# A change to a kernel

A Trainium2 kernel in raw Bass. Each change is traced through the code before it is run; then its result is given, and at the end why.

## The inputs

The reference program's inputs, by name, type and shape:

~~~text
x: float32 [16, 56, 256]
ctx_1024: float32 [16, 1500, 128]
mask_BxS2_bf1: bool [16, 1500]
L0_xattn_Wq: float32 [256, 2048]
L0_xattn_Wk: float32 [128, 1024]
L0_xattn_Wv: float32 [128, 1024]
L0_xattn_Wo: float32 [2048, 256]
L0_ffn_factors: float32 [8, 256, 256]
L0_ffn_bias: float32 [256]
L1_xattn_Wq: float32 [256, 2048]
L1_xattn_Wk: float32 [128, 2048]
L1_xattn_Wv: float32 [128, 2048]
L1_xattn_Wo: float32 [2048, 256]
L1_xattn_gq: float32 [128]
L1_xattn_gk: float32 [128]
L1_ffn_w_router: float32 [256, 16]
L1_ffn_we1: float32 [16, 256, 128]
L1_ffn_we3: float32 [16, 256, 128]
L1_ffn_we2: float32 [16, 128, 256]
L1_ffn_ws1: float32 [256, 512]
L1_ffn_ws3: float32 [256, 512]
L1_ffn_ws2: float32 [512, 256]
~~~

## The kernel

This version passes the check below. Parts that the changes do not touch are left out, as marked.

~~~python
import collections
import itertools
from collections import namedtuple
from contextlib import ExitStack
import concourse.bass as bass
from concourse import mybir
F32 = mybir.dt.float32
F32R = mybir.dt.float32r
BF16 = mybir.dt.bfloat16
U8 = mybir.dt.uint8
ALU = mybir.AluOpType
ACT = mybir.ActivationFunctionType
AX = mybir.AxisListType
B, QS, D = 16, 56, 256
S, C = 1500, 128
H, HD, G0 = 16, 128, 8
KT, NT = 125, 12
QW, HALF = H * QS, H * QS // 2
TT, NTT = 112, 8
KC = D // 128
# ... lines 21 to 36 left out
def plan():
    made = collections.Counter()
    def add(kind, b):
# ... lines 40 to 58 left out
ORDER = [("S", 0, 0), ("S", 0, 1), ("S", 1, 0), ("S", 1, 1), ("D", 0, 0), ("D", 0, 1), ("-", 0, 0)]
ORDER += [("S", t, half) for t in range(2, NT) for half in range(2)]
assert len(ORDER) % 3 == 0
def need(eng, sem, value):
    if isinstance(value, int) and value <= 0:
        return
    eng.wait_ge(sem, value)
def layer_norm_vector(dve, m, s):
# ... lines 67 to 72 left out
    dve.tensor_scalar(m.vareps[:, :], m.meanvar[:, :, 1], LN_EPS, None, ALU.add).then_inc(s.ln_var, 1)
    dve.wait_ge(s.ln_std, 1)
    dve.reciprocal(m.rstd[:, :], m.std[:, :]).then_inc(s.ln_rstd, 1)
    dve.wait_ge(s.ln_rstd, 1)
    for j in range(NTT):
        dve.tensor_scalar(m.xn[:, j, :], m.x[:, j, :], m.meanvar[:, j, 0:1], m.rstd[:, j:j + 1],
                          ALU.subtract, ALU.mult).then_inc(s.xn, 1)
def layer_norm_scalar(act, m, s):
    act.wait_ge(s.ln_var, 1)
    act.activation(m.std[:, :], m.vareps[:, :], ACT.Sqrt).then_inc(s.ln_std, 1)
# ... lines 83 to 93 left out
PRE_RING = [job for job in PRE if job[0] not in "MT"]
PRE_SIDE = [job for job in PRE if job[0] in "MT"]
NPRE = 5
def copied_by(job):
    kind, half, i = job
# ... lines 99 to 101 left out
def before_attention(nc, m, a, tag, sem):
    s = semaphores(sem, tag, LN_SEMAPHORES + ["ld_x", "ld_mask", "ld_const", "ld_ident", "ld_w0", "ld_wq0", "ld_wq1", "ld_wq2", "ld_wq3", "ld_w1", "ld_land", "ld_nat", "const", "ready",
                 "on_act", "on_dve", "f_hi", "g_hi", "x_hi", "mcount", "ctx_hi", "q_hi", "ctx_lo", "kept",
                 "side_pe", "side_dve"])
    with ExitStack() as ctx:
        sb = lambda n, sh, dt: ctx.enter_context(nc.sbuf_tensor(f"{tag}_{n}", sh, dt))
        bk = [ctx.enter_context(nc.psum_tensor(f"{tag}_bk{i}", [128, 512], F32)) for i in range(NPRE)]
# ... lines 109 to 114 left out
        xn = lambda j: xn_most[:, j, :] if j < 6 else xn_rest[:, j - 6, :]
# ... lines 116 to 119 left out
        vareps, std, rstd = sb("vareps", [TT, NTT], F32), sb("std", [TT, NTT], F32), sb("rstd", [TT, NTT], F32)
# ... lines 121 to 132 left out
        def _(sp):
# ... lines 134 to 142 left out
            sp.wait_ge(s.ready, 8)
# ... lines 144 to 151 left out
        def _(act):
            def root(half):
                four = slice(4 * half, 4 * half + 4)
                act.wait_ge(s.ln_var, half + 1)
                act.activation(std[:, four], vareps[:, four], ACT.Sqrt).then_inc(s.ln_std, 1)
            for job in PRE_RING:
# ... lines 158 to 163 left out
                if job == ("q", 0, 6):
                    act.wait_ge(s.ld_land, 16)
                    act.activation(m.chi0[:, :], m.land[:, :], ACT.Copy).then_inc(s.ctx_hi, 1)
                if job == ("q", 1, 0):
                    act.wait_ge(s.on_act, copied(("q", 0, 14)))
                    act.wait_ge(s.on_dve, copied(("q", 0, 15)))
                    act.activation(m.qhi0[:, :], q_first, ACT.Copy).then_inc(s.q_hi, 1)
                if job == ("q", 1, 5):
                    act.wait_ge(s.ld_nat, 16)
                    act.wait_ge(s.ready, PRE_RING.index(("turn", 1, 1)) + 1)
                    act.activation(m.xq[:, :, :].bitcast(F32R), nat[:, :, :], ACT.Copy).then_inc(s.kept, 1)
                if kind == "fold":
                    act.wait_ge(s.ready, n)
                    act.activation(pair(fold_hi, i), bank[:, :], ACT.Copy, scale=SCALE).then_inc(s.f_hi, 1)
                elif kind == "gram":
                    act.wait_ge(s.ready, n)
                    act.activation(m.norm_hi[:, 512 * i:512 * i + 512], bank[:, :], ACT.Copy).then_inc(s.g_hi, 1)
                elif kind == "turn":
                    act.wait_ge(s.ready, n)
                    act.activation(xhi[:, i, half_of(half)], bank[:, 0:HALF], ACT.Copy).then_inc(s.x_hi, 1)
                elif kind == "q" and copied_by(job) == "act":
                    act.wait_ge(s.ready, n)
                    act.activation(q_rows(half, i), bank[:, 0:HALF].rearrange("p (b q) -> p b q", q=QS), ACT.Copy).then_inc(s.on_act, 1)
        @block.gpsimd
        def _(pool):
            for i in range(NLOW):
                pool.wait_ge(s.ctx_hi, 1)
                cols = slice(S // NLOW * i, S // NLOW * (i + 1))
                pool.tensor_tensor(m.clo0[:, cols], m.land[:, cols], m.chi0[:, cols].bitcast(F32), ALU.subtract).then_inc(s.ctx_lo, 1)
            pool.wait_ge(s.q_hi, 1)
            pool.tensor_tensor(m.qlo0[:, :], q_first, m.qhi0[:, :].bitcast(F32), ALU.subtract).then_inc(s.kept, 1)
        @block.vector
        def _(dve):
            def norm_sums(half):
# ... lines 198 to 203 left out
                four = slice(4 * half, 4 * half + 4)
                dve.wait_ge(s.ln_aggr, 4 * half + 4)
                dve.tensor_scalar(vareps[:, four], meanvar[:, four, 1], LN_EPS, None, ALU.add).then_inc(s.ln_var, 1)
            def norm_rows(half):
                four = slice(4 * half, 4 * half + 4)
                dve.wait_ge(s.ln_std, half + 1)
                dve.reciprocal(rstd[:, four], std[:, four]).then_inc(s.ln_rstd, 1)
                dve.wait_ge(s.ln_rstd, half + 1)
                for j in range(4 * half, 4 * half + 4):
                    dve.tensor_scalar(xn(j), m.x[:, j, :], meanvar[:, j, 0:1], rstd[:, j:j + 1],
                                      ALU.subtract, ALU.mult).then_inc(s.xn, 1)
            def side_job(job):
# ... lines 216 to 218 left out
                if kind == "M":
                    t, cols = i // 2, half_of(i % 2)
                    bias = m.mask_bias[:, 0, t:t + 1]
                    if t == 0:
                        dve.wait_ge(s.const, 4)
                        dve.tensor_scalar(m.top[:, cols], bank[0:KT, 0:HALF], bias, None, ALU.add).then_inc(s.side_dve, 1)
                    else:
                        dve.wait_ge(s.side_dve, n - 1)
                        dve.scalar_tensor_tensor(m.top[:, cols], bank[0:KT, 0:HALF], bias, m.top[:, cols], ALU.add, ALU.max).then_inc(s.side_dve, 1)
# ... lines 228 to 240 left out
            for job in PRE:
# ... lines 242 to 257 left out
                if job == ("gram", 0, 1):
                    dve.wait_ge(s.ld_mask, 16)
                    dve.tensor_scalar(m.mask_bias[:, :, :], masku[:, :, :], MASKED, -MASKED, ALU.mult, ALU.add).then_inc(s.const, 1)
                    dve.tensor_copy(maskf[:, :, :], masku[:, :, :]).then_inc(s.mcount, 1)
                    dve.wait_ge(s.mcount, 1)
                    dve.tensor_reduce(msum[:, :], maskf[:, :, :], AX.X, ALU.add).then_inc(s.mcount, 1)
                if copied_by(job) != "dve":
                    continue
                dve.wait_ge(s.ready, n)
                if kind == "fold":
                    dve.wait_ge(s.f_hi, i + 1)
                    dve.scalar_tensor_tensor(pair(fold_lo, i), bank[:, :], SCALE, pair(fold_hi, i).bitcast(F32),
                                             ALU.mult, ALU.subtract).then_inc(s.on_dve, 1)
                elif kind == "gram":
                    dve.wait_ge(s.g_hi, i + 1)
                    cols = slice(512 * i, 512 * i + 512)
                    dve.tensor_tensor(m.norm_lo[:, cols], bank[:, :], m.norm_hi[:, cols].bitcast(F32),
                                      ALU.subtract).then_inc(s.on_dve, 1)
                elif kind == "valid":
                    dve.tensor_scalar(m.valid[:, :], bank[:, 0:B], 1.0, None, ALU.min).then_inc(s.on_dve, 1)
                elif kind == "turn":
                    dve.wait_ge(s.x_hi, 2 * half + i + 1)
                    dve.tensor_tensor(xlo[:, i, half_of(half)], bank[:, 0:HALF], xhi[:, i, half_of(half)].bitcast(F32),
                                      ALU.subtract).then_inc(s.on_dve, 1)
# ... lines 282 to 284 left out
        def _(pe):
# ... lines 286 to 302 left out
            for job in PRE:
# ... lines 304 to 309 left out
                if n >= NPRE:
                    old = PRE_RING[n - NPRE]
                    pe.wait_ge(s.on_act if copied_by(old) == "act" else s.on_dve, copied(old))
# ... lines 313 to 328 left out
                elif kind == "turn":
                    pe.wait_ge(s.ld_ident, 16)
                    pe.wait_ge(s.xn, 4 * half + 4)
# ... lines 332 to 342 left out
                last.then_inc(s.ready, 1)
# ... lines 344 to 350 left out
def first_attention(nc, m, a, tag, sem):
# ... lines 352 to 356 left out
    with ExitStack() as ctx:
        sb = lambda n, sh, dt: ctx.enter_context(nc.sbuf_tensor(f"{tag}_{n}", sh, dt))
# ... lines 359 to 380 left out
        def wait_bank(pe, b, kind, t, half):
            at = ORDER.index((kind, t, half)) - 3
            while True:
                if at < 0:
                    b, at = b - 1, at + len(ORDER)
# ... lines 386 to 417 left out
        def _(act):
            def query_high(b):
                need(act, s.scores, 2 * NT * (b - 1))
                act.activation(qhi[b % 2][:, :], m.qs[:, b, :, :].rearrange("p h q -> p (h q)"), ACT.Copy).then_inc(s.q_hi, 1)
            def context_high(b, part):
# ... lines 423 to 427 left out
                act.activation(chi[b % 2][:, cols], land[:, cols], ACT.Copy).then_inc(s.ctx_hi, 1)
            def nat_high(b):
                act.wait_ge((s.ld_nat0, s.ld_nat1)[b % 2], 16 * ((b + 1) // 2))
                act.wait_ge(s.side_dve, number(last_of(b - 1, "NA"), "MTNA"))
                act.activation(xq[:, :, :].bitcast(F32R), nat[b % 2][:, :, :], ACT.Copy).then_inc(s.nat_hi, 1)
# ... lines 433 to 441 left out
            def norms_out(b):
                act.wait_ge(s.sum_dve, NBLK * (b + 1))
                act.wait_ge(s.sum_act, NBLK_A * (b + 1))
                act.activation(m.rk[:, b, :, :], msq[:, :, :], ACT.Copy, bias=RMS_EPS, scale=1.0 / HD).then_inc(s.rk_pre, 1)
            def exp(b, t):
# ... lines 447 to 451 left out
                for i in range(2):
                    act.wait_ge(s.scores, 2 * (NT * b + t) + i + 1)
                    act.activation(P[t % NP][:, HALF * i:HALF * i + HALF], bank_of("S", t, i)[0:KT, 0:HALF], ACT.Exp,
                                   bias=m.mask_bias[:, b, t:t + 1]).then_inc(s.probs, 1)
            def values_out(b):
                act.wait_ge(s.pv, NT * b + NT)
                dst = m.qs[:, b, :, :].rearrange("p (a h) q -> p a (h q)", a=2)
                act.activation(dst, psO[:, :, 0:HALF], ACT.Copy, scale=m.valid[:, b:b + 1]).then_inc(s.o_raw, 1)
            def sums_out(b, half):
                act.wait_ge(s.den, 2 * b + half + 1)
                need(act, s.o_done, 2 * b)
                act.activation(den[:, half, :], bank_of("D", 0, half)[:, 0:HALF], ACT.Copy).then_inc(s.den_out, 1)
# ... lines 464 to 467 left out
            for b in range(B):
                for t in range(NT):
# ... lines 470 to 481 left out
                    for n in STEP_JOBS[b, t]:
                        if JOBS[n].kind == "A":
                            add_up(n)
                        if JOBS[n].kind == "V":
                            i = JOBS[n].i
                            act.wait_ge(s.side_pe, n + 1)
                            act.activation(m.vo[:, 2 * i:2 * i + 2, :], side[n % 3][:, :], ACT.Copy).then_inc(s.side_act, 1)
# ... lines 489 to 495 left out
        def _(pool):
            def context_low(b, i):
                pool.wait_ge(s.ctx_hi, 2 * b - 1 if i == 0 else 2 * b)
                cols = slice(S // NLOW * i, S // NLOW * (i + 1))
                pool.tensor_tensor(clo[b % 2][:, cols], land[:, cols], chi[b % 2][:, cols].bitcast(F32),
                                   ALU.subtract).then_inc(s.ctx_lo, 1)
            def query_low(b):
# ... lines 503 to 505 left out
                pool.tensor_tensor(qlo[b % 2][:, :], m.qs[:, b, :, :].rearrange("p h q -> p (h q)"),
                                   qhi[b % 2][:, :].bitcast(F32), ALU.subtract).then_inc(s.q_lo, 1)
            def add(b, t):
                pool.wait_ge(s.probs, 2 * (NT * b + t + 1))
                if t == 1:
                    need(pool, s.den, 2 * b)
                    pool.tensor_tensor(acc[:, :], P[0][:, :], P[1][:, :], ALU.add).then_inc(s.acc, 1)
                else:
                    pool.wait_ge(s.acc, (NT - 1) * b + t - 1)
                    pool.tensor_tensor(acc[:, :], acc[:, :], P[t % NP][:, :], ALU.add).then_inc(s.acc, 1)
            def halve(n):
                buf = prod[(number(n, "N") - 1) % NPROD]
                pool.wait_ge(s.side_dve, number(n, "MTNA"))
                pool.tensor_tensor(buf[:, :, 0:C // 2], buf[:, :, 0:C // 2], buf[:, :, C // 2:C], ALU.add).then_inc(s.half_sum, 1)
# ... lines 520 to 531 left out
            for b in range(B):
                for t in range(NT):
                    if t == 10 and b + 1 < B:
                        make_shift(b + 1)
                    if t > 0:
                        add(b, t)
# ... lines 538 to 550 left out
        def _(dve):
            def keep_max(n):
# ... lines 553 to 555 left out
                bias = m.mask_bias[:, b, t:t + 1]
                dve.wait_ge(s.side_pe, n + 1)
                if t == 0:
                    dve.tensor_scalar(top[:, cols], bank, bias, None, ALU.add).then_inc(s.side_dve, 1)
                else:
                    dve.wait_ge(s.side_dve, number(job_at("M", b, JOBS[n].i - 2), "MTNA"))
                    dve.scalar_tensor_tensor(top[:, cols], bank, bias, top[:, cols], ALU.add, ALU.max).then_inc(s.side_dve, 1)
# ... lines 563 to 568 left out
            def twice_less_high(b):
                need(dve, s.nat_hi, b)
                dve.scalar_tensor_tensor(xq[:, :, :].bitcast(F32), nat[b % 2][:, :, :], 2.0, xq[:, :, :].bitcast(F32),
                                         ALU.mult, ALU.subtract).then_inc(s.xq, 1)
            def multiply(n):
                kind, b, i = JOBS[n]
                at = number(n, kind) - 1
                if n == first_of(b, "N"):
                    dve.wait_ge(s.xq, b + 1)
                if kind == "N":
                    need(dve, s.sum_dve, at + 1 - NPROD)
                    to, (t, g) = prod[at % NPROD], BLOCKS_N[i]
                else:
                    need(dve, s.sum_act, at + 1 - NPROD_ACT)
                    to, (t, g) = prod_act[at % NPROD_ACT], BLOCKS_A[i]
# ... lines 584 to 586 left out
                dve.tensor_tensor(to[:, :, :], bank, xt.unsqueeze(1).to_broadcast([KT, 4, C]),
                                  ALU.mult).then_inc(s.side_dve, 1)
            def add_up(b, i):
                (t, g), at = BLOCKS_N[i], NBLK * b + i
                if i == 0:
                    need(dve, s.rk_pre, b)
                dve.wait_ge(s.half_sum, at + 1)
                dve.tensor_reduce(msq[:, t, 4 * g:4 * g + 4], prod[at % NPROD][:, :, 0:C // 2], AX.X, ALU.add).then_inc(s.sum_dve, 1)
            def invert(b, j):
                dve.wait_ge(s.den_out, 2 * b + j // 4 + 1)
                part = den[:, j // 4, TT * (j % 4):TT * (j % 4) + TT]
                dve.reciprocal(part, part).then_inc(s.inv, 1)
# ... lines 599 to 610 left out
            for b in range(B):
                for t in range(NT):
# ... lines 613 to 615 left out
                    for at, n in enumerate(jobs):
                        side_job(n)
                        if at == 3 and b > 0 and 2 <= t < 2 + QBLK:
                            invert(b - 1, t - 2)
                    if b == B - 1 and 2 <= t < 2 + QBLK and len(jobs) < 4:
                        invert(b - 1, t - 2)
# ... lines 622 to 624 left out
            for j in range(QBLK):
                invert(B - 1, j)
        @block.tensor
        def _(pe):
# ... lines 629 to 651 left out
            def sums(b, half):
                pe.wait_ge(s.acc, (NT - 1) * (b + 1))
                wait_bank(pe, b + 1, "D", 0, half)
                pe.matmul(bank_of("D", 0, half)[:, 0:HALF], m.ones[0:KT, :], acc[:, HALF * half:HALF * half + HALF],
                          start=True, stop=True).then_inc(s.den, 1)
            def side_job(n):
# ... lines 658 to 675 left out
                elif kind == "V":
                    pe.wait_ge(s.ld_wv, 16)
                    pe.wait_ge(s.ld_wo, 16)
                    for c in range(2):
                        last = pe.matmul(bank[:, D * c:D * c + D], m.wvT[:, i, :], m.vo[:, 2 * i + c, :], start=True, stop=True)
# ... lines 681 to 709 left out
def second_attention(nc, m, a, tag, sem):
# ... lines 711 to 714 left out
    with ExitStack() as ctx:
        sb = lambda n, sh, dt: ctx.enter_context(nc.sbuf_tensor(f"{tag}_{n}", sh, dt))
# ... lines 717 to 749 left out
        def _(act):
            def high_parts(b, par):
                need(act, s.ld_land, 16 * b)
                need(act, s.scores, NT * (b - 1))
                act.activation(chi[par][:, :], land[:, :], ACT.Copy).then_inc(s.ctx_hi, 1)
                act.activation(qhi[par][:, :], m.qs[:, bass.ds(b, 1), :, :].rearrange("p o h q -> p (o h q)"),
                               ACT.Copy).then_inc(s.q_hi, 1)
# ... lines 757 to 764 left out
            def values_out(b):
                act.wait_ge(s.pv, NT * b + NT)
                dst = m.qs[:, bass.ds(b, 1), :, :].rearrange("p o (a h) q -> p (o a) (h q)", a=2)
                act.activation(dst, psO[:, :, 0:HALF], ACT.Copy).then_inc(s.o_raw, 1)
# ... lines 769 to 777 left out
            def keep_fold(i):
                act.wait_ge(s.fold_pe, i + 1)
                act.activation(fold_rows(i), fold_bank(i), ACT.Copy).then_inc(s.fold_act, 1)
# ... lines 781 to 788 left out
            for i in range(KC):
                act.wait_ge(s.y_pe, i + 1)
                act.activation(land[:, HALF * i:HALF * i + HALF], slots[:, 0, i, 0:HALF], ACT.Copy).then_inc(s.y_act, 1)
        @block.gpsimd
        def _(pool):
            def low_parts(b, par):
                pool.wait_ge(s.ctx_hi, b + 1)
                pool.tensor_tensor(clo[par][:, :], land[:, :], chi[par][:, :].bitcast(F32), ALU.subtract).then_inc(s.ctx_lo, 1)
            def add(b, par, t):
                pool.wait_ge(s.probs, NT * b + t + 1)
                if t == 1:
                    need(pool, s.den, b)
                    pool.tensor_tensor(acc[:, :], P[0][:, :], P[1][:, :], ALU.add).then_inc(s.acc, 1)
                else:
                    pool.wait_ge(s.acc, (NT - 1) * b + t - 1)
                    pool.tensor_tensor(acc[:, :], acc[:, :], P[t % NP][:, :], ALU.add).then_inc(s.acc, 1)
            def body(b, par, nxt, nxt2):
                for t in range(NT):
                    if t > 0:
                        add(b, par, t)
# ... lines 809 to 813 left out
        def _(dve):
            def scale_scores(b, par, t):
# ... lines 816 to 818 left out
                rk = m.rk[:, bass.ds(b, 1), t, :].rearrange("p o (a h) -> p (o a) h", a=2).unsqueeze(3)
                dve.tensor_tensor(scaled[t % 2][:, :].rearrange("p (a h q) -> p a h q", a=2, q=QS), src,
                                  rk.to_broadcast([KT, 2, H // 2, QS]), ALU.mult).then_inc(s.scaled, 1)
            def query_low(b, par):
                dve.wait_ge(s.q_hi, b + 1)
                dve.tensor_tensor(qlo[par][:, :], m.qs[:, bass.ds(b, 1), :, :].rearrange("p o h q -> p (o h q)"),
                                  qhi[par][:, :].bitcast(F32), ALU.subtract).then_inc(s.q_lo, 1)
            def invert(b):
                dve.wait_ge(s.den, b + 1)
                need(dve, s.o_done, 2 * b)
                for half in range(2):
                    dve.reciprocal(inv[:, half, :], norm_banks[:, half, 0:HALF]).then_inc(s.inv, 1)
# ... lines 831 to 836 left out
            def body(b, par, nxt, nxt2):
                start = isinstance(b, int) and b == 0
                for t in range(NT):
                    for bt, tt in tile_ahead(LAG, b, t):
                        scale_scores(bt, bt % 2, tt)
                    if t == 0 and not start:
                        invert(b - 1)
# ... lines 844 to 858 left out
            invert(B - 1)
            normalise(B - 1)
        @block.tensor
        def _(pe):
# ... lines 863 to 909 left out
            def fold(i):
# ... lines 911 to 913 left out
                for c in range(2):
                    last = pe.matmul(fold_bank(i)[:, D * c:D * c + D], m.wvT1[:, 2 * i + c, :], m.vo[:, 2 * i + c, :], start=True, stop=True)
# ... lines 916 to 923 left out
                for half in range(2):
                    scores_half(0, 0, t, half)
            for i in range(5, 8):
                fold(i)
            batches(pe, body)
            pe.wait_ge(s.scaled, NT * B)
            pe.wait_ge(s.o_done, B)
            values_fold(0, range(0, 4))
            sums(B - 1)
            values_fold(0, range(4, H)).then_inc(s.y_pe, 1)
# ... lines 934 to 947 stand in the diff
    MID += [("r", 1, h)] if h < H else []
    MID += [("k", 1, h - 1)] if h >= 1 else []
RING = [job for job in MID if job[0] not in ("ms", "ya")]
NRING = 7
NWQ = 4
# ... lines 953 to 959 stand in the diff
def layer_norm_half_vector(dve, m, s, half):
    tiles = range(4 * half, 4 * half + 4)
    for j in tiles:
        dve.bn_stats(m.stats[:, j, :], m.x[:, j, :]).then_inc(s.ln_stats, 1)
    for j in tiles:
        dve.wait_ge(s.ln_stats, j + 1)
        dve.bn_aggr(m.meanvar[:, j, :], m.stats[:, j, :]).then_inc(s.ln_aggr, 1)
    four = slice(4 * half, 4 * half + 4)
    dve.wait_ge(s.ln_aggr, 4 * half + 4)
    dve.tensor_scalar(m.vareps[:, four], m.meanvar[:, four, 1], LN_EPS, None, ALU.add).then_inc(s.ln_var, 1)
    dve.wait_ge(s.ln_std, half + 1)
    dve.reciprocal(m.rstd[:, four], m.std[:, four]).then_inc(s.ln_rstd, 1)
    dve.wait_ge(s.ln_rstd, half + 1)
    for j in tiles:
        dve.tensor_scalar(m.xn[:, j, :], m.x[:, j, :], m.meanvar[:, j, 0:1], m.rstd[:, j:j + 1],
                          ALU.subtract, ALU.mult).then_inc(s.xn, 1)
def layer_norm_half_scalar(act, m, s, half):
    four = slice(4 * half, 4 * half + 4)
    act.wait_ge(s.ln_var, half + 1)
    act.activation(m.std[:, four], m.vareps[:, four], ACT.Sqrt).then_inc(s.ln_std, 1)
def between_layers(nc, m, a, tag, sem):
# ... lines 981 to 987 stand in the diff
        yT = m.xnT
        fac = sb("fac", [128, KC, RANK, D], F32)
        fsum = sb("fsum", [128, KC, D], F32)
        bias = sb("bias", [TT, D], F32)
        wq = fac[:, :, :, :].rearrange("p k r d -> p k (r d)")
        wqh = [sb(f"wqh{i}", [128, KC, HD], F32R) for i in range(NWQ)]
        wql = [sb(f"wql{i}", [128, KC, HD], F32R) for i in range(NWQ)]
        xhi, xlo = sb("xhi", [128, KC, QW], F32R), sb("xlo", [128, KC, QW], F32R)
        wkT = sb("wkT", [HD, H, C], F32)
        gains = sb("gains", [HD, 2], F32)
        gain = sb("gain", [HD, 1], F32)
# ... lines 999 to 1006 stand in the diff
        qn = [sb(f"qn{i}", [HD, HALF], F32) for i in range(2)]
        block = ctx.enter_context(nc.Block())
        bank_of = lambda job: bk[RING.index(job) % NRING]
        qs_of = lambda half, h: m.qs[:, 8 * half:8 * half + 8, h, :]
        wide = lambda bank: bank[:, 0:HALF].rearrange("p (b q) -> p b q", q=QS)
        @block.sync
        def _(sp):
            sp.dma_start(fac[:, :, :, :], a.factors).then_inc(s.ld_fac, 16)
            sp.dma_start(bias[:, :], a.bias.to_broadcast([TT, D])).then_inc(s.ld_bias, 16)
# ... lines 1016 to 1018 left out
            sp.dma_start(wq[:, :, :], a.wq1).then_inc(s.ld_wq, 16)
# ... lines 1020 to 1022 left out
            sp.wait_ge(s.ready, RING.index(("y", 1, 1)) + 1)
            sp.dma_start(m.vo[:, :, :], a.wo1).then_inc(s.ld_next, 16)
            sp.wait_ge(s.ld_next, 64)
        @block.gpsimd
        def _(pool):
            for i in range(2):
                pool.memset(rhi[i][:, :].bitcast(F32), 0.0).then_inc(s.zero, 1)
                pool.memset(rlo[i][:, :].bitcast(F32), 0.0).then_inc(s.zero, 1)
            pool.wait_ge(s.ld_bias, 16)
            def weights_low(n):
                need(pool, s.ready, RING.index(("q", (n - NWQ) // H, (n - NWQ) % H)) + 1 if n >= NWQ else 0)
                pool.wait_ge(s.w_hi, n + 1)
# ... lines 1035 to 1056 stand in the diff
                act.wait_ge(s.ms, H * half + H)
                act.activation(std[half][:, :], bk[7][0:H, 0:HALF], ACT.Sqrt, bias=m.eps[0:H, 0:1], scale=1.0 / HD).then_inc(s.std, 1)
            def round_inverse(half):
                act.wait_ge(s.rinv, 4 * half + 4)
                act.wait_ge(s.zero, 4)
                act.activation(rhi[half][0:H, :], std[half][:, :], ACT.Copy).then_inc(s.r_hi, 1)
            def weights_high(n):
                act.wait_ge(s.ld_wq, 16)
                need(act, s.ready, RING.index(("q", (n - NWQ) // H, (n - NWQ) % H)) + 1 if n >= NWQ else 0)
                act.activation(wqh[n % NWQ][:, :, :], wq[:, :, HD * (n % H):HD * (n % H) + HD], ACT.Copy).then_inc(s.w_hi, 1)
            act.activation(m.rk[:, :, :, :], m.rk[:, :, :, :], ACT.Sqrt).then_inc(s.rk_std, 1)
            act.activation(ident_r[:, :], m.ident[:, :], ACT.Copy).then_inc(s.one_r, 1)
            act.activation(one_r[:, :], m.row_of[:, 128 - H:255], ACT.Copy).then_inc(s.one_r, 1)
            for job in MID:
                kind, half, i = job
                cols = slice(HALF * half, HALF * half + HALF)
                if job == ("t1", 0, 0) or job == ("q", 0, 3):
                    layer_norm_half_scalar(act, m, s1, half if kind == "t1" else 1)
                if job == ("y", 1, 1) or job == ("q", 0, 8):
                    layer_norm_half_scalar(act, m, s2, 0 if kind == "y" else 1)
# ... lines 1077 to 1083 stand in the diff
                if kind == "ms" and i == H - 1:
                    root(half)
                if taken_by(job) != "act" and kind not in ("t2", "q"):
                    continue
                bank = bank_of(job)
                act.wait_ge(s.ready, RING.index(job) + 1)
                if kind == "y":
                    act.activation(yT[:, i, cols], bank[:, 0:HALF], ACT.Copy).then_inc(s.on_act, 1)
                elif kind == "t1":
                    act.activation(m.xnT[:, i, cols], bank[:, 0:HALF], ACT.Copy).then_inc(s.on_act, 1)
                elif kind == "t2":
                    act.activation(xhi[:, i, cols], bank[:, 0:HALF], ACT.Copy).then_inc(s.x_hi, 1)
# ... lines 1096 to 1107 stand in the diff
                    act.activation(qs_of(half, i), wide(bank), ACT.Copy).then_inc(s.on_act, 1)
        @block.vector
        def _(dve):
            def invert(half, part):
                dve.wait_ge(s.std, half + 1)
                piece = std[half][:, TT * part:TT * part + TT]
                dve.reciprocal(piece, piece).then_inc(s.rinv, 1)
            def inverse_low(half):
# ... lines 1116 to 1121 stand in the diff
            dve.tensor_scalar(gain[:, :], gains[:, 0:1], gains[:, 1:2], SCALE, ALU.mult, ALU.mult).then_inc(s.gain, 1)
# ... lines 1123 to 1135 stand in the diff
                    invert(1, i - 10)
                if job == ("r", 0, 15):
                    inverse_low(1)
                bank = bank_of(job)
                dve.wait_ge(s.ready, RING.index(job) + 1)
                if kind == "o":
                    two = m.x[:, 4 * half + 2 * i:4 * half + 2 * i + 2, :]
                    dve.tensor_tensor(two, bank[0:TT, :].rearrange("p (j d) -> p j d", d=D), two, ALU.add).then_inc(s.on_dve, 1)
                    if i == 1:
# ... lines 1145 to 1151 stand in the diff
                    if i == 1:
                        dve.wait_ge(s.on_dve, taken(job))
                        dve.wait_ge(s1.xn, 4 * half + 4)
                        layer_norm_half_vector(dve, m, s2, half)
                elif kind == "t2":
                    dve.wait_ge(s.x_hi, 2 * half + i + 1)
# ... lines 1158 to 1164 stand in the diff
                    if half == 1 and i < 2:
                        dve.wait_ge(s.ready, RING.index(("k", 0, H - 2 + i)) + 1)
                    dve.wait_ge(s.on_act if taken_by(("q", half, i)) == "act" else s.on_dve, taken(("q", half, i)))
                    dve.scalar_tensor_tensor(qn[i % 2][:, :].rearrange("p (b q) -> p b q", q=QS), wide(bank), gain[:, 0:1],
                                             qs_of(half, i), ALU.mult, ALU.mult).then_inc(s.on_dve, 1)
        @block.tensor
        def _(pe):
            for job in MID:
                kind, half, i = job
                cols = slice(HALF * half, HALF * half + HALF)
                if kind == "ms":
                    pe.wait_ge(s.sq_lo, H * half + i + 1)
                    pe.wait_ge(s.one_r, 2)
# ... lines 1178 to 1185 stand in the diff
                if n >= NRING and job != ("y", 1, 1):
# ... lines 1187 to 1193 stand in the diff
                        last = pe.matmul(bank[:, 0:HALF], m.vo[:, h, 128 * i:128 * i + 128], qs_of(half, h), start=h == 0, stop=h == H - 1)
                    if kind == "ya":
                        continue
                elif kind == "o":
                    pe.wait_ge(s.on_act, taken(("y", half, 1)))
                    for c in range(4):
                        j = 4 * half + 2 * i + c // 2
                        last = pe.transpose(bank[0:TT, 128 * c:128 * c + 128], yT[:, c % 2, TT * j:TT * j + TT], m.ident[:, :])
                elif kind in ("t1", "t2"):
                    pe.wait_ge((s1 if kind == "t1" else s2).xn, 4 * half + 4)
                    for c in range(4):
                        j = 4 * half + c
                        last = pe.transpose(bank[:, TT * c:TT * c + TT], m.xn[:, j, 128 * i:128 * i + 128], m.ident[0:TT, 0:TT])
                elif kind == "f":
                    pe.wait_ge(s.on_act, taken(("t1", half, 1)))
                    pe.wait_ge(s.fac, 1)
                    for c in range(2):
                        j = 4 * half + 2 * i + c
                        for kc in range(KC):
                            last = pe.matmul(bank[0:TT, D * c:D * c + D], m.xnT[:, kc, TT * j:TT * j + TT], fsum[:, kc, :],
                                             start=kc == 0, stop=kc == KC - 1)
# ... lines 1215 to 1221 stand in the diff
                        last = pe.matmul(bank[:, 0:HALF], wqh[n % NWQ][:, kc, :], xhi[:, kc, cols], start=False, stop=kc == KC - 1)
                elif kind == "r":
                    pe.wait_ge(s.r_lo, half + 1)
                    pe.wait_ge(s.one_r, 2)
                    one = ident_r[:, i:i + 1].to_broadcast([128, 128])
                    pe.matmul(bank[:, 0:HALF], one, rlo[half][:, :], start=True, stop=False)
                    last = pe.matmul(bank[:, 0:HALF], one, rhi[half][:, :], start=False, stop=True)
                else:
                    pe.wait_ge(s.on_dve, taken(("r", half, i)))
                    pe.wait_ge(s.ld_wk, 16)
                    last = pe.matmul(bank[:, 0:HALF], wkT[:, i, :], qn[i % 2][:, :], start=True, stop=True)
                last.then_inc(s.ready, 1)
# ... lines 1234 to 1243 left out
    return next(g for g, (units, half) in enumerate(GROUPS) if u in units)
# ... lines 1245 to 1248 left out
def after_attention(nc, m, a, out, tag, sem):
    s = semaphores(sem, tag, LN_SEMAPHORES + ["ld_r", "ld_e", "pad", "o_pe", "o_dve", "y_pe", "y_act", "t_pe", "t_act", "x_hi", "x_lo",
                 "route", "logit", "exp", "best", "rt", "w_hi", "w_lo", "h1", "h3", "silu", "hid", "h_hi", "h_lo", "y", "add", "st_out"])
    with ExitStack() as ctx:
        sb = lambda n, sh, dt: ctx.enter_context(nc.sbuf_tensor(f"{tag}_{n}", sh, dt))
        bk = [ctx.enter_context(nc.psum_tensor(f"{tag}_bk{i}", [128, 512], F32)) for i in range(8)]
# ... lines 1255 to 1265 left out
        we = [sb(f"we{i}", [128, 2 * KC * 128 + D], F32) for i in range(NWE)]
# ... lines 1267 to 1269 left out
        whi = [sb(f"whi{i}", [128, 2 * KC * 128 + D], F32R) for i in range(NW)]
        wlo = [sb(f"wlo{i}", [128, 2 * KC * 128 + D], F32R) for i in range(NW)]
# ... lines 1272 to 1275 left out
        bank_o = lambda i: bk[(4, 5, 6, 7)[i]]
        bank_y = lambda i: bk[(6, 7)[i]]
        bank_t = lambda i: bk[(4, 5, 6, 7)[i]]
        bank_route = bk[6]
        bank_h1 = lambda u: bk[u % 2]
        bank_h3 = lambda u: bk[2 + u % 2]
        def bank_out(half, j):
            return bk[4 + 2 * half + j // 2][0:TT, D * (j % 2):D * (j % 2) + D]
        @block.sync
        def _(sp):
            sp.dma_start(wr[:, :, :], a.w_router).then_inc(s.ld_r, 16)
            for e in range(NEXP):
                if e >= NWE:
                    sp.wait_ge(s.w_lo, e - NWE + 1)
# ... lines 1290 to 1293 left out
            for half in range(2):
                for i in range(2):
                    sp.wait_ge(s.add, 4 * (len(GROUPS) - 2 + half) + 2 * i + 2)
# ... lines 1297 to 1300 left out
        def _(act):
            def weights_high(e):
# ... lines 1303 to 1305 left out
                act.activation(whi[e % NW][:, :], we[e % NWE][:, :], ACT.Copy).then_inc(s.w_hi, 1)
            def tokens_high(half):
                for kc in range(KC):
                    n = 2 * half + kc
                    act.wait_ge(s.t_pe, n + 1)
                    act.activation(m.xnT[:, kc, half_of(half)], bank_t(n)[:, 0:HALF], ACT.Copy).then_inc(s.t_act, 1)
                act.wait_ge(s.t_act, 2 * half + 2)
                act.activation(xhi[:, :, half_of(half)], m.xnT[:, :, half_of(half)], ACT.Copy).then_inc(s.x_hi, 1)
            def values_out(i):
                act.wait_ge(s.y_pe, i + 1)
                act.activation(yT[1][:, i, :], bank_y(i)[:, 0:HALF], ACT.Copy).then_inc(s.y_act, 1)
# ... lines 1317 to 1320 left out
            def hidden_high(u):
# ... lines 1322 to 1324 left out
                act.activation(hhi[u % NPART][:, :], hid[u % NHID][:, :], ACT.Copy).then_inc(s.h_hi, 1)
# ... lines 1326 to 1353 left out
        def _(pool):
            def weights_low(e):
                if e >= NW:
                    pool.wait_ge(s.y, 2 * last_group_of(e - NW) + 2)
                pool.wait_ge(s.w_hi, e + 1)
                pool.tensor_tensor(wlo[e % NW][:, :], we[e % NWE][:, :], whi[e % NW][:, :].bitcast(F32), ALU.subtract).then_inc(s.w_lo, 1)
            def tokens_low(half):
                pool.wait_ge(s.x_hi, half + 1)
                pool.tensor_tensor(xlo[:, :, half_of(half)], m.xnT[:, :, half_of(half)], xhi[:, :, half_of(half)].bitcast(F32),
                                   ALU.subtract).then_inc(s.x_lo, 1)
            weights_low(0)
            weights_low(1)
            tokens_low(0)
            weights_low(2)
            weights_low(3)
            tokens_low(1)
            for e in range(SHARED, NEXP):
                weights_low(e)
        @block.vector
        def _(dve):
            def rows_in(half):
                for i in range(2 * half, 2 * half + 2):
                    dve.wait_ge(s.o_pe, i + 1)
                    two = m.x[:, 2 * i:2 * i + 2, :]
                    dve.tensor_tensor(two, bank_o(i)[0:TT, :].rearrange("p (j d) -> p j d", d=D), two, ALU.add).then_inc(s.o_dve, 1)
# ... lines 1379 to 1384 left out
            def hidden_low(u):
# ... lines 1386 to 1388 left out
                dve.tensor_tensor(hlo[u % NPART][:, :], hid[u % NHID][:, :], hhi[u % NPART][:, :].bitcast(F32),
                                  ALU.subtract).then_inc(s.h_lo, 1)
            def add_rows(g, i):
                units, half = GROUPS[g]
                e = UNITS[units[0]][0]
                need(dve, s.add, added_before(g))
                dve.wait_ge(s.y, 2 * g + i + 1)
                for j in range(2 * i, 2 * i + 2):
                    weight = 1.0 / (TOPK + 1.0) if e < SHARED else cw[:, 4 * half + j, e - SHARED:e - SHARED + 1]
                    row = m.x[:, 4 * half + j, :]
                    dve.scalar_tensor_tensor(row, bank_out(half, j), weight, row, ALU.mult, ALU.add).then_inc(s.add, 1)
            def norm_sums(half):
# ... lines 1401 to 1406 left out
                four = slice(4 * half, 4 * half + 4)
                dve.wait_ge(s.ln_aggr, 4 * half + 4)
                dve.tensor_scalar(m.vareps[:, four], m.meanvar[:, four, 1], LN_EPS, None, ALU.add).then_inc(s.ln_var, 1)
            def norm_rows(half):
                four = slice(4 * half, 4 * half + 4)
                dve.wait_ge(s.ln_std, half + 1)
                dve.reciprocal(m.rstd[:, four], m.std[:, four]).then_inc(s.ln_rstd, 1)
                dve.wait_ge(s.ln_rstd, half + 1)
                for j in range(4 * half, 4 * half + 4):
                    dve.tensor_scalar(m.xn[:, j, :], m.x[:, j, :], m.meanvar[:, j, 0:1], m.rstd[:, j:j + 1],
                                      ALU.subtract, ALU.mult).then_inc(s.xn, 1)
            def logits():
# ... lines 1419 to 1422 left out
                dve.tensor_tensor(lsub[:, :, :], lg, lmax[:, :].unsqueeze(2).to_broadcast([TT, NTT, E]),
                                  ALU.subtract).then_inc(s.logit, 1)
# ... lines 1425 to 1434 left out
            def weights():
                dve.wait_ge(s.rt, NTT)
                dve.tensor_tensor(sel[:, :, :], ex[:, :, 0:E], rest[:, :, 0:E], ALU.subtract).then_inc(s.rt, 1)
                dve.wait_ge(s.rt, NTT + 1)
                dve.tensor_reduce(top[:, :], sel[:, :, :], AX.X, ALU.add).then_inc(s.rt, 1)
# ... lines 1440 to 1442 left out
                dve.scalar_tensor_tensor(cw[:, :, :], sel[:, :, :], TOPK / (TOPK + 1.0),
                                         rtop[:, :].unsqueeze(2).to_broadcast([TT, NTT, E]), ALU.mult, ALU.mult).then_inc(s.rt, 1)
# ... lines 1445 to 1481 left out
        def _(pe):
            def gates(u):
                e, half = UNITS[u]
                pe.wait_ge(s.w_lo, e + 1)
# ... lines 1486 to 1495 left out
            def rows_out(g):
# ... lines 1497 to 1500 left out
                need(pe, s.add, added_before(g))
                for j in range(4):
                    tokens = slice(TT * j, TT * j + TT)
                    y = bank_out(half, j)
                    for u in units:
# ... lines 1506 to 1508 left out
                        hi, lo = whi[e % NW][:, 512:512 + D], wlo[e % NW][:, 512:512 + D]
# ... lines 1510 to 1514 left out
            for kind, i in SEQ:
# ... lines 1516 to 1519 left out
                elif kind == "o":
# ... lines 1521 to 1523 left out
                    for c in range(4):
                        at = TT * (2 * (i % 2) + c // 2)
                        last = pe.transpose(bank_o(i)[0:TT, 128 * c:128 * c + 128], yT[half][:, c % 2, at:at + TT], m.ident[:, :])
# ... lines 1527 to 1532 left out
                elif kind == "t":
                    half, kc = i // 2, i % 2
                    pe.wait_ge(s.xn, 4 * half + 4)
# ... lines 1536 to 1539 left out
                    for c in range(4):
                        last = pe.transpose(bank_t(i)[:, TT * c:TT * c + TT], m.xn[:, 4 * half + c, 128 * kc:128 * kc + 128],
# ... lines 1542 to 1551 left out
def build(nc, a, out):
    with ExitStack() as ctx:
        sb = lambda n, sh, dt: ctx.enter_context(nc.sbuf_tensor(n, sh, dt))
# ... lines 1555 to 1562 left out
        m.x = sb("x", [TT, NTT, D], F32)
        def with_norm_buffers(run, *args):
            with ExitStack() as inner:
                add = lambda n, sh: inner.enter_context(nc.sbuf_tensor(f"{args[0]}_{n}", sh, F32))
                m.xn, m.xnT = add("xn", [TT, NTT, D]), add("xnT", [128, KC, QW])
                m.stats, m.meanvar = add("stats", [TT, NTT, 6]), add("meanvar", [TT, NTT, 2])
                m.vareps, m.std, m.rstd = add("vareps", [TT, NTT]), add("std", [TT, NTT]), add("rstd", [TT, NTT])
                run(*args[1:])
        kept = ExitStack()
        m.spare = kept.enter_context(nc.sbuf_tensor("spare", [128, H * D], F32))
        m.land = kept.enter_context(nc.sbuf_tensor("land", [C, S], F32))
        m.vo = m.spare[:, :].rearrange("p (h d) -> p h d", d=D)
# ... lines 1575 to 1589 left out
        with ExitStack() as early:
            m.wvT1 = early.enter_context(nc.sbuf_tensor("wvT1", [HD, H, C], F32))
# ... lines 1592 to 1636 left out
~~~

## The check

Each version is built for the chip and then run in the instruction-level simulator with its race detector on. The run must end, and the outputs must be finite and agree with the reference within bounds. A version can fail by a data race, a semaphore race, a deadlock, NaN or inf, wrong values, a read of memory that it has not written, or a refusal by the build. The simulator fills memory that was never written with NaN and refuses most reads of bytes that still belong to an earlier tile. The race detector takes semaphore waits and drains, with what follows from them, as order. Queue order serves between TensorE's matmuls and transposes, except in the row-tile case below; on another engine it does not order a compute instruction's write after an earlier compute instruction's read, whatever the distance. It also counts as data races, when nothing orders them, two engines on one PSUM bank and 32-partition quadrant, reads included; two matmuls from different row tiles of one tiling mode into one bank and quadrant; and two Pool instructions in which different Q7 cores both read or both write the same 16 partitions, the cores being counted from each operand's start partition. A wait on an engine's compute instruction covers its earlier compute instructions. Most reads of SBUF or PSUM bytes last written under another tensor's name are refused, padding included.

## Change 1, to the kernel above

~~~diff
--- before.py
+++ after.py
@@ -934,14 +934,15 @@
             values_fold(1, range(H)).then_inc(s.y_pe, 1)
 MID = [("y", 0, 0), ("y", 0, 1), ("y", 1, 0), ("o", 0, 0), ("o", 0, 1), ("ya", 1, 1)]
 MID += [("t1", 0, 0), ("t1", 0, 1), ("f", 0, 0), ("f", 0, 1), ("y", 1, 1), ("t2", 0, 0), ("t2", 0, 1), ("o", 1, 0), ("o", 1, 1)]
-for h in range(H + 1):
-    MID += [("q", 0, h)] if h < H else []
-    MID += [("ms", 0, h - 1)] if h >= 1 else []
+for h in range(H):
+    MID += [("q", 0, h)]
+    MID += [("ms", 0, h - 2)] if h >= 2 else []
     MID += [("t1", 1, 0), ("t1", 1, 1), ("f", 1, 0), ("f", 1, 1)] if h == 5 else []
     MID += [("t2", 1, 0), ("t2", 1, 1)] if h == 10 else []
 for h in range(H + 10):
     MID += [("q", 1, h)] if h < H else []
-    MID += [("ms", 1, h - 1)] if 1 <= h <= H else []
+    MID += [("ms", 0, H - 2 + h)] if h < 2 else []
+    MID += [("ms", 1, h - 2)] if 2 <= h < H + 2 else []
     MID += [("r", 0, h - 9)] if 9 <= h < H + 9 else []
     MID += [("k", 0, h - 10)] if h >= 10 else []
 for h in range(H + 1):
@@ -953,7 +954,7 @@
 def taken_by(job):
     kind, half, i = job
     if kind == "q":
-        return "dve" if half == 0 and i % 2 else "act"
+        return "dve" if half == 0 else "act"
     return {"y": "act", "t1": "act", "k": "act", "o": "dve", "f": "dve", "r": "dve", "t2": "dve"}.get(kind)
 def taken(job):
     return sum(taken_by(j) == taken_by(job) for j in RING[:RING.index(job) + 1])
@@ -981,7 +982,7 @@
     s1 = semaphores(sem, tag + "1", LN_SEMAPHORES)
     s2 = semaphores(sem, tag + "2", LN_SEMAPHORES)
     s = semaphores(sem, tag, ["ld_fac", "ld_bias", "ld_wq", "ld_wk", "ld_g", "ld_next", "ready", "on_act", "on_dve", "fac", "gain",
-                 "zero", "one_r", "bias", "rk_std", "rk_inv", "x_hi", "w_hi", "w_lo", "sq", "sq_hi", "sq_lo", "ms", "std", "rinv", "r_hi", "r_lo"])
+                 "zero", "one_r", "bias", "rk_std", "rk_inv", "x_hi", "w_hi", "w_lo", "w_lo1", "sq", "sq_hi", "sq_lo", "ms", "std", "rinv", "r_hi", "r_lo"])
     with ExitStack() as ctx:
         sb = lambda n, sh, dt: ctx.enter_context(nc.sbuf_tensor(f"{tag}_{n}", sh, dt))
         bk = [ctx.enter_context(nc.psum_tensor(f"{tag}_bk{i}", [128, 512], F32)) for i in range(8)]
@@ -999,8 +1000,8 @@
         ident_r = sb("ident_r", [128, 128], F32R)
         one_r = sb("one_r", [128, 128 + H - 1], F32R)
         sq = [sb(f"sq{i}", [HD, HALF], F32) for i in range(2)]
-        sqh = [sb(f"sqh{i}", [HD, HALF], F32R) for i in range(2)]
-        sql = [sb(f"sql{i}", [HD, HALF], F32R) for i in range(2)]
+        sqh = [sb(f"sqh{i}", [HD, HALF], F32R) for i in range(3)]
+        sql = [sb(f"sql{i}", [HD, HALF], F32R) for i in range(3)]
         std = [sb(f"std{i}", [H, HALF], F32) for i in range(2)]
         rhi = [sb(f"rhi{i}", [128, HALF], F32R) for i in range(2)]
         rlo = [sb(f"rlo{i}", [128, HALF], F32R) for i in range(2)]
@@ -1035,22 +1036,23 @@
                 pool.tensor_tensor(wql[n % NWQ][:, :, :], wq[:, :, HD * (n % H):HD * (n % H) + HD], wqh[n % NWQ][:, :, :].bitcast(F32),
                                    ALU.subtract).then_inc(s.w_lo, 1)
             def square_low(n):
-                need(pool, s.ms, n - 1)
+                need(pool, s.ms, n - 2)
+                pool.wait_ge(s.sq, n + 1)
                 pool.wait_ge(s.sq_hi, n + 1)
-                pool.tensor_tensor(sql[n % 2][:, :], sq[n % 2][:, :], sqh[n % 2][:, :].bitcast(F32), ALU.subtract).then_inc(s.sq_lo, 1)
-            def add_bias(half):
-                pool.wait_ge(s1.xn, 4 * half + 4)
-                four = m.x[:, 4 * half:4 * half + 4, :]
-                pool.tensor_tensor(four, four, bias[:, :].unsqueeze(1).to_broadcast([TT, 4, D]), ALU.add).then_inc(s.bias, 1)
-            add_bias(0)
-            for n in range(NWQ - 1):
+                pool.tensor_tensor(sql[n % 3][:, :], sq[n % 2][:, :], sqh[n % 3][:, :].bitcast(F32), ALU.subtract).then_inc(s.sq_lo, 1)
+            def add_bias(j):
+                pool.wait_ge(s1.xn, j // 4 * 4 + 4)
+                pool.tensor_tensor(m.x[:, j, :], m.x[:, j, :], bias[:, :], ALU.add).then_inc(s.bias, 1)
+            for j in range(4):
+                add_bias(j)
+            for n in range(0, NWQ - 1, 2):
                 weights_low(n)
             for n in range(2 * H):
-                if n == 3:
-                    add_bias(1)
                 square_low(n)
-                if n + NWQ - 1 < 2 * H:
+                if n % 2 == 1 and n + NWQ - 1 < 2 * H:
                     weights_low(n + NWQ - 1)
+                if n < 4:
+                    add_bias(4 + n)
         @block.scalar
         def _(act):
             def root(half):
@@ -1077,7 +1079,7 @@
                 if job == ("y", 1, 0):
                     for n in range(NWQ - 1):
                         weights_high(n)
-                if job == ("q", 1, 2):
+                if job == ("q", 1, 6):
                     round_inverse(0)
                 if job == ("k", 0, 13):
                     round_inverse(1)
@@ -1096,12 +1098,11 @@
                 elif kind == "q":
                     n = H * half + i
                     need(act, s.sq_lo, n - 1)
-                    act.activation(sq[i % 2][:, :], bank[:, 0:HALF], ACT.Square).then_inc(s.sq, 1)
+                    act.activation(sq[n % 2][:, :], bank[:, 0:HALF], ACT.Square).then_inc(s.sq, 1)
+                    need(act, s.ms, n - 2)
+                    act.activation(sqh[n % 3][:, :], bank[:, 0:HALF], ACT.Square).then_inc(s.sq_hi, 1)
                     if taken_by(job) == "act":
                         act.activation(qs_of(half, i), wide(bank), ACT.Copy).then_inc(s.on_act, 1)
-                    act.wait_ge(s.sq, n + 1)
-                    need(act, s.ms, n - 1)
-                    act.activation(sqh[i % 2][:, :], sq[i % 2][:, :], ACT.Copy).then_inc(s.sq_hi, 1)
                     if n + NWQ - 1 < 2 * H:
                         weights_high(n + NWQ - 1)
                 else:
@@ -1116,6 +1117,11 @@
                 dve.wait_ge(s.r_hi, half + 1)
                 dve.wait_ge(s.zero, 4)
                 dve.tensor_tensor(rlo[half][0:H, :], std[half][:, :], rhi[half][0:H, :].bitcast(F32), ALU.subtract).then_inc(s.r_lo, 1)
+            def weights_low(n):
+                need(dve, s.ready, RING.index(("q", (n - NWQ) // H, (n - NWQ) % H)) + 1 if n >= NWQ else 0)
+                dve.wait_ge(s.w_hi, n + 1)
+                dve.tensor_tensor(wql[n % NWQ][:, :, :], wq[:, :, HD * (n % H):HD * (n % H) + HD], wqh[n % NWQ][:, :, :].bitcast(F32),
+                                  ALU.subtract).then_inc(s.w_lo1, 1)
             dve.wait_ge(s.ld_fac, 16)
             dve.tensor_reduce(fsum[:, :, :], fac[:, :, :, :].rearrange("p k r d -> p k d r"), AX.X, ALU.add).then_inc(s.fac, 1)
             dve.wait_ge(s.ld_g, 16)
@@ -1123,13 +1129,17 @@
             dve.wait_ge(s.rk_std, 1)
             for i in range(B):
                 dve.reciprocal(m.rk[:, i, :, :], m.rk[:, i, :, :]).then_inc(s.rk_inv, 1)
+            for n in range(1, NWQ - 1, 2):
+                weights_low(n)
             for job in RING:
                 kind, half, i = job
+                if kind == "q" and half == 1 and 2 <= i < 6:
+                    invert(0, i - 2)
+                if kind == "q" and i % 2 == 0 and H * half + i + NWQ - 1 < 2 * H:
+                    weights_low(H * half + i + NWQ - 1)
                 if taken_by(job) != "dve":
                     continue
                 if job == ("r", 0, 0):
-                    for part in range(4):
-                        invert(0, part)
                     inverse_low(0)
                     dve.wait_ge(s.gain, 1)
                 if kind == "r" and half == 0 and 10 <= i < 14:
@@ -1145,7 +1155,7 @@
                         dve.wait_ge(s.on_dve, taken(job))
                         layer_norm_half_vector(dve, m, s1, half)
                 elif kind == "f":
-                    dve.wait_ge(s.bias, half + 1)
+                    dve.wait_ge(s.bias, 4 * half + 4)
                     two = m.x[:, 4 * half + 2 * i:4 * half + 2 * i + 2, :]
                     dve.scalar_tensor_tensor(two, bank[0:TT, :].rearrange("p (j d) -> p j d", d=D), float(RANK) ** -0.5, two,
                                              ALU.mult, ALU.add).then_inc(s.on_dve, 1)
@@ -1158,7 +1168,7 @@
                     dve.tensor_tensor(xlo[:, i, HALF * half:HALF * half + HALF], bank[:, 0:HALF],
                                       xhi[:, i, HALF * half:HALF * half + HALF].bitcast(F32), ALU.subtract).then_inc(s.on_dve, 1)
                 elif kind == "q":
-                    dve.wait_ge(s.sq, H * half + i + 1)
+                    dve.wait_ge(s.sq_hi, H * half + i + 1)
                     dve.tensor_copy(qs_of(half, i), wide(bank)).then_inc(s.on_dve, 1)
                 else:
                     need(dve, s.ready, RING.index(("k", half, i - 2)) + 1 if i >= 2 else 0)
@@ -1178,8 +1188,9 @@
                     if half == 1 and i == 0:
                         pe.wait_ge(s.std, 1)
                     one = one_r[:, H - 1 - i:H - 1 - i + 128]
-                    pe.matmul(bk[7][:, 0:HALF], one, sql[i % 2][:, :], start=i == 0, stop=False)
-                    pe.matmul(bk[7][:, 0:HALF], one, sqh[i % 2][:, :], start=False, stop=i == H - 1).then_inc(s.ms, 1)
+                    at = (H * half + i) % 3
+                    pe.matmul(bk[7][:, 0:HALF], one, sql[at][:, :], start=i == 0, stop=False)
+                    pe.matmul(bk[7][:, 0:HALF], one, sqh[at][:, :], start=False, stop=i == H - 1).then_inc(s.ms, 1)
                     continue
                 n = RING.index(("y", half, i) if kind == "ya" else job)
                 bank = bk[n % NRING]
@@ -1187,7 +1198,7 @@
                     old = RING[n - NRING]
                     pe.wait_ge(s.on_act if taken_by(old) == "act" else s.on_dve, taken(old))
                     if old[0] == "q":
-                        pe.wait_ge(s.sq, H * old[1] + old[2] + 1)
+                        pe.wait_ge(s.sq_hi, H * old[1] + old[2] + 1)
                 if kind in ("y", "ya"):
                     heads = {"ya": range(0, H // 2), "y": range(H // 2 if (half, i) == (1, 1) else 0, H)}[kind]
                     for h in heads:
@@ -1215,7 +1226,7 @@
                 elif kind == "q":
                     pe.wait_ge(s.on_dve, taken(("t2", half, 1)))
                     n = H * half + i
-                    pe.wait_ge(s.w_lo, n + 1)
+                    pe.wait_ge((s.w_lo, s.w_lo1)[n % 2], n // 2 + 1)
                     for kc in range(KC):
                         pe.matmul(bank[:, 0:HALF], wql[n % NWQ][:, kc, :], xhi[:, kc, cols], start=kc == 0, stop=False)
                         pe.matmul(bank[:, 0:HALF], wqh[n % NWQ][:, kc, :], xlo[:, kc, cols], start=False, stop=False)
~~~

### Trace

**Step 1, the diff in order.**
- MID: `ms(half, h-2)` replaces `ms(half, h-1)`. `ms(0,14)` and `ms(0,15)` now follow `q(1,0)` and `q(1,1)`.
- `taken_by`: all `q(0,*)` copies go to Vector.
- New semaphore `w_lo1`.
- `sqh`, `sql`: 2 to 3 buffers of [128, 448].
- Pool: `square_low` by 3; `add_bias` per tile j, moved; only even `weights_low`.
- Scalar: `round_inverse(0)` moves to `q(1,6)`; `sqh` is squared straight from PSUM.
- Vector: odd `weights_low` into `wql`; `invert(0,*)` at `q(1,2..5)`; `bias` wait 4*half+4; the q copy waits `sq_hi`.
- PE: `at` mod 3, bank release on `sq_hi`, parity choice of `w_lo`/`w_lo1`.

**Step 2, do the weight counts match?** Pool makes 0 and 2, then n+3 for odd n: 4, 6, ..., 30, sixteen in all. Vector makes 1, then n+3 at even q: 3, 5, ..., 31, also sixteen. PE waits `n // 2 + 1`: n=0 gives w_lo 1, n=17 gives w_lo1 9 (1, 3, ..., 17), n=31 gives 16. Each value marks exactly that weight.

**Step 3, is `wql`/`wqh` reused safely?** Slot n%4 keeps its parity, so its writer stays the same. Both makers need ready of q(n-4), and that matmul waited for its low part, so the reader of `wqh` had finished too. Scalar's `weights_high` has the same ready wait. `wq` is covered for Vector by `w_hi`, raised after Scalar's `ld_wq` wait.

**Step 4, `weights_low(1)` stands before Vector's loop: can it stall?** It needs w_hi 2, made by Scalar at the top of `y(1,0)`, after `y(0,0)` and `y(0,1)`, which need only PE. Scalar also waits ld_wq. `fac` is raised by Vector before this block; lines 1016 to 1018 are left out, so any further wait there is not known. The printed lines show no cycle.

**Step 5, the three-slot squares.** At n, Scalar writes `sq[n%2]` after sq_lo n-1, so Pool has read n-2. It writes `sqh[n%3]` after ms n-2, so PE has finished n-3; sq_lo n-1 covers Pool's read of n-3. Pool writes `sql[n%3]` after ms n-2. PE uses (16*half+i)%3: n=16 gives slot 1 on all three engines. Pool waits both sq and sq_hi. The removed Scalar wait `s.sq, n + 1` guarded the read of sq that is gone.

**Step 6, PSUM sharing on a q bank.** In half 0 Scalar reads twice, and the second read raises sq_hi; Vector's `dve.wait_ge(s.sq_hi, ...)` puts its copy after both. PE reuses the bank after on_dve and sq_hi. In half 1 Scalar makes all three reads, the last raising on_act. The page on PSUM in the Trainium skill makes two engines reading one bank and quadrant together a collision; these waits exclude it.

**Step 7, layer norm s1 half 1.** Vector, at `o(1,1)`, waits ln_std 2, made when Scalar reaches `q(0,3)`. Can Scalar get there? q0, q1 and q2 need weights 0, 1, 2, all made already. Their old banks are f00, f01 (Vector, earlier) and y11 (Scalar). Scalar's q2 needs sq_lo 1. Pool does `square_low(0)` before `add_bias(4)`, which waits s1.xn 8. So sq_lo 1 exists and Scalar reaches q3. Vector then finishes xn 8, Pool goes on, and Vector makes weight 3 at q0.

**Step 8, layer norm s2 half 1.** Vector, at `f(1,1)`, waits for Scalar at `q(0,8)`. q6 uses weight 6 (Pool at n=3), q7 uses weight 7 (Vector at q4, before f(1,1)). Banks: q6 at ring 24 replaces ring 17 = q3, q7 replaces q4, both copied earlier. Scalar's q7 needs ms 5, and `ms(0,4)` follows q6 on PE. `f(1,0)` itself needs bias 8: `add_bias(7)` comes after `weights_low(6)`, whose w_hi 7 Scalar gives at the end of q3. No cycle.

**Step 9, does Vector wait on Scalar in a ring?** At q n, `weights_low(n+3)` waits w_hi n+4, the end of Scalar's q n. That needs ready n, ready n-1, sq_lo n-1 and ms n-2; `ms` n-3 follows q n-1 on PE. None needs Vector's copy of q n.

**Step 10, bank 7 at the half boundary.** PE order: q(1,0), ms(0,14), q(1,1), ms(0,15), q(1,2), ms(1,0). Scalar at n=16 needs ms 14 and at n=17 ms 15, both issued earlier. `root(0)` follows Scalar's q(1,1) and waits ms 16. `ms(1,0)` waits std 1 before start=True, so the bank is read first. Accumulation groups do not mix, and the ring uses only banks 0 to 6.

**Step 11, inverse chain.** Vector at q(1,2) waits std 1, available after q(1,1); PE's q17 uses weight 17, made at q(0,14). The four inverts end at q(1,5), and their weights 21 and 23 wait only on Scalar's q18 and q20. Scalar at q(1,6) waits rinv 4. Vector at `r(0,0)`, after q(1,9), waits r_hi 1. `ms(1,15)` falls at h=17; `invert(1,0)` at r(0,10) is h=19.

**Step 12, bias.** j=0..3 wait xn 4, j=4..7 wait xn 8; f waits bias 4 or 8. Tiles are disjoint and all operands start at partition 0, so the Q7 cores match.

**Step 13, m.qs.** Vector's copy over `qs_of(0,i)` follows ready of q, past y's reads; `r(0,i)` waits on_dve, and k's write follows r.

**Step 14, legality and space.** Square from PSUM into F32R in SBUF is an ordinary activation; Vector's subtraction into F32R matches the `xlo` form. Growth is 2*1792 = 3584 bytes per partition; the total cannot be formed, since lines 1555 to 1562 and 1575 to 1589 are left out. One more semaphore is small.

**Step 15, weighing.** No fault follows from the printed lines. The riskiest new access is Vector's read of a q bank beside Scalar's two squares, closed by the `sq_hi` wait. The riskiest order is `add_bias(4)` on Pool, closed by `square_low(0)` before it. SBUF space and the hidden DMA wait remain unseen. The forecast is a pass.

Verdict before the run: it passes the check (chance of passing: 86 in 100).

### Result

The version passed the check. It also gave the right result on a Trainium2 chip.

## Why change 1 passed

A near version deadlocked:

~~~text
DeadlockException: Deadlock detected!
simulate(): machine quiescent with 6 timeline(s) still parked — deadlock:
  Core 0: ACT waits for DVE, DVE waits for ACT.
  Core 0: ACT is stuck at I-16730 (EventSemaphore, just before kernel.py:1064): mid_rinv (Sem197) is 0 and must be >= 4. DVE I-17152 (Reciprocal, kernel.py:1115) would add 1, but comes 7 instructions after I-17141, where DVE is stuck; 7 more instructions would add to it.
  Core 0: DVE is stuck at I-17141 (TensorTensor, kernel.py:1123): mid_w_hi (Sem189) is 21 and must be >= 22. ACT I-16740 (Activation, kernel.py:1068) would add 1, but comes 7 instructions after I-16730, where ACT is stuck; 10 more instructions would add to it.
[cut]
~~~

From that version to this one:

~~~diff
--- before.py
+++ after.py
@@ -1080,5 +1080,5 @@
                     for n in range(NWQ - 1):
                         weights_high(n)
-                if job == ("q", 1, 2):
+                if job == ("q", 1, 6):
                     round_inverse(0)
                 if job == ("k", 0, 13):
@@ -1134,4 +1134,6 @@
             for job in RING:
                 kind, half, i = job
+                if kind == "q" and half == 1 and 2 <= i < 6:
+                    invert(0, i - 2)
                 if kind == "q" and i % 2 == 0 and H * half + i + NWQ - 1 < 2 * H:
                     weights_low(H * half + i + NWQ - 1)
@@ -1139,6 +1141,4 @@
                     continue
                 if job == ("r", 0, 0):
-                    for part in range(4):
-                        invert(0, part)
                     inverse_low(0)
                     dve.wait_ge(s.gain, 1)
~~~

The easiest place to break was the new mutual dependence of Vector and Scalar. Vector now makes odd `wql` tiles, and `weights_low(21)` at `q(1,2)` needs `w_hi` 22. Scalar raises that only at the end of its own `q(1,2)`, with `weights_high(21)`.

In the near version `round_inverse(0)` stood at the top of Scalar's `q(1,2)` and waited `rinv` 4, while the four `invert(0, part)` calls stood at `r(0,0)`, after `q(1,9)`. The message shows that circle: ACT at `mid_rinv` 0 of 4, DVE at `mid_w_hi` 21 of 22.

Here `if kind == "q" and half == 1 and 2 <= i < 6:` places the inverts on Vector at `q(1,2)` to `q(1,5)`. Between them stand only weights 21 and 23, which need `w_hi` 22 and 24, from Scalar's `q(1,2)` and `q(1,4)`. `if job == ("q", 1, 6):` puts the `rinv` wait after both. The inverts need `std` 1, from `root(0)`, which follows Scalar's `q(1,1)`. The kernel before the change was safe with the old placement because Pool made all low weights and Vector skipped the `q(1,*)` jobs. The deciding rule, that two in-order queues may not stand at waits that each need an increment lying behind the other's wait, comes from the code order and the message.

The trace in hindsight. The forecast was right. Step 11 decided it: weights 21 and 23 wait on Scalar's q18 and q20, the inverts end at `q(1,5)`, and `rinv` 4 is awaited only at `q(1,6)`. Step 9 alone would not suffice, since it leaves out the `rinv` wait. Step 15 ranked the shared q bank and `add_bias(4)` as riskiest and did not name the inverse chain, where the near version deadlocked. Weights 29 and 31, which Vector makes after `r(0,0)`, at `q(1,10)` and `q(1,12)`, were covered only by the general statement of step 9 and not traced against the `r` and `k` jobs around them. The pass settles the doubts of steps 4, 14 and 15: the hidden lines 1016 to 1018 cause no stall, and the SBUF space suffices.

To carry over. When work that waits on another engine is moved onto an in-order queue, list for each such wait where the other engine raises it and which waits stand in front of that increment. Check above all any wait there that is met by later work on the first queue.
